# Re-homing of PSUM regions for the hidden-state transposes, the gated transposes and the second token embedding, with a reordered prologue and input loads

A Trainium2 kernel in raw Bass, reviewed for correctness before it was run.

## The reference

~~~python
import numpy as np
import jax
import jax.numpy as jnp
def _softmax(x, axis=-1):
    return jax.nn.softmax(x, axis=axis)
def _gelu(x):
    return jax.nn.gelu(x, approximate=True)
def _silu(x):
    return jax.nn.silu(x)
def _sigmoid(x):
    return jax.nn.sigmoid(x)
def _layernorm(x, axis=-1, eps=1e-05):
    m = jnp.mean(x, axis=axis, keepdims=True)
    v = jnp.var(x, axis=axis, keepdims=True)
    return (x - m) / jnp.sqrt(v + eps)
def _scatter_add(tgt, idx, src, axis=0):
    return tgt.at[idx].add(src)
def _segment_sum(src, seg, n):
    return jax.ops.segment_sum(src, seg, n)
kernel_name = 'mk_vit_tower_postln_d1_tok_img768_r4_9e89ca'
def setup_inputs(seed: int=0):
    np.random.seed(seed)
    _w = jnp.asarray
    def _rec_inputs():
        import jax
        import jax.numpy as jnp
        _rk = jax.random.key(seed)
        x = -0.00040386 + 0.999972 * jax.random.normal(jax.random.fold_in(_rk, 1), (32, 64, 64, 3), jnp.float32)
        return x
    x = _rec_inputs()
    def _L0_tok_setup():
        import jax, jax.numpy as jnp
        import numpy as np
        IMG = 64
        PATCH = 16
        C = 3
        D = 192
        NP_ = (IMG // PATCH) ** 2
        B = 64
        def _patchify(x):
            Bn, H, Wd, Cn = x.shape
            hp, wp = (H // PATCH, Wd // PATCH)
            x = x.reshape(Bn, hp, PATCH, wp, PATCH, Cn)
            x = x.transpose(0, 1, 3, 2, 4, 5)
            return x.reshape(Bn, hp * wp, PATCH * PATCH * Cn)
        key = jax.random.key(seed)
        k1, k2, k3 = jax.random.split(key, 3)
        x = jax.random.normal(k1, (B, IMG, IMG, C), dtype=jnp.float32)
        patch_dim = C * PATCH * PATCH
        W = jax.random.normal(k2, (patch_dim, D), dtype=jnp.float32) / np.sqrt(patch_dim)
        b = jnp.zeros((D,), dtype=jnp.float32)
        pos_emb = jax.random.normal(k3, (NP_, D), dtype=jnp.float32) * 0.02
        return {'x': x, 'W': W, 'b': b, 'pos_emb': pos_emb}
    _L0_tok_all = _L0_tok_setup()
    _L0_tok_in = {k: v for k, v in _L0_tok_all.items() if k in ('W', 'b', 'pos_emb')}
    del _L0_tok_all
    def _L0_attn_setup():
        import jax, jax.numpy as jnp
        import numpy as np
        EMBED_DIM = 192
        NUM_HEADS = 12
        HEAD_DIM = EMBED_DIM // NUM_HEADS
        SEG_LEN = 64
        DILATION = 1
        def _dilated_mask(seq_len):
            idx = jnp.arange(seq_len)
            seg_id = idx // SEG_LEN
            on_stride = idx % SEG_LEN % DILATION == 0
            valid = (seg_id[:, None] == seg_id[None, :]) & on_stride[:, None] & on_stride[None, :]
            return jnp.where(valid, 0.0, -jnp.inf).astype(jnp.float32)
        key = jax.random.key(seed)
        ks = jax.random.split(key, 9)
        B, S, E = (2, 512, EMBED_DIM)
        w = lambda k: jax.random.normal(k, (E, E), jnp.float32) * 0.02
        b = lambda k: jax.random.normal(k, (E,), jnp.float32) * 0.02
        return {'x': jax.random.normal(ks[0], (B, S, E), jnp.float32), 'Wq': w(ks[1]), 'bq': b(ks[2]), 'Wk': w(ks[3]), 'bk': b(ks[4]), 'Wv': w(ks[5]), 'bv': b(ks[6]), 'Wo': w(ks[7]), 'bo': b(ks[8])}
    _L0_attn_all = _L0_attn_setup()
    _L0_attn_in = {k: v for k, v in _L0_attn_all.items() if k in ('Wq', 'bq', 'Wk', 'bk', 'Wv', 'bv', 'Wo', 'bo')}
    del _L0_attn_all
    def _L0_ffn_setup():
        import jax, jax.numpy as jnp
        import numpy as np
        DIM = 192
        NUM_HEADS = 12
        HEAD_DIM = DIM // NUM_HEADS
        SCALE = HEAD_DIM ** (-0.5)
        NUM_EXPERTS = 8
        RANK = 16
        ALPHA = 32
        TOPK = 2
        SCALING = ALPHA / RANK
        B, S = (8, 256)
        key = jax.random.key(seed)
        ks = jax.random.split(key, 12)
        d, e, r = (DIM, NUM_EXPERTS, RANK)
        inp = {'x': jax.random.normal(ks[0], (B, S, d), jnp.float32), 'Wg': jax.random.normal(ks[1], (e, d), jnp.float32) * 0.02, 'bg': jax.random.normal(ks[2], (e,), jnp.float32) * 0.02, 'Wqkv': jax.random.normal(ks[3], (3 * d, d), jnp.float32) * 0.02, 'bqkv': jax.random.normal(ks[4], (3 * d,), jnp.float32) * 0.02, 'Wproj': jax.random.normal(ks[5], (d, d), jnp.float32) * 0.02, 'bproj': jax.random.normal(ks[6], (d,), jnp.float32) * 0.02, 'A': jax.random.normal(ks[7], (e, r, d), jnp.float32) * 0.05, 'ba': jax.random.normal(ks[8], (e, r), jnp.float32) * 0.02, 'Bm': jax.random.normal(ks[9], (e, 3 * d, r), jnp.float32) * 0.05, 'bb': jax.random.normal(ks[10], (e, 3 * d), jnp.float32) * 0.02}
        return inp
    _L0_ffn_all = _L0_ffn_setup()
    _L0_ffn_in = {k: v for k, v in _L0_ffn_all.items() if k in ('Wg', 'bg', 'Wqkv', 'bqkv', 'Wproj', 'bproj', 'A', 'ba', 'Bm', 'bb')}
    del _L0_ffn_all
    return {'x': x, 'L0_tok_W': _L0_tok_in['W'], 'L0_tok_b': _L0_tok_in['b'], 'L0_tok_pos_emb': _L0_tok_in['pos_emb'], 'L0_attn_Wq': _L0_attn_in['Wq'], 'L0_attn_bq': _L0_attn_in['bq'], 'L0_attn_Wk': _L0_attn_in['Wk'], 'L0_attn_bk': _L0_attn_in['bk'], 'L0_attn_Wv': _L0_attn_in['Wv'], 'L0_attn_bv': _L0_attn_in['bv'], 'L0_attn_Wo': _L0_attn_in['Wo'], 'L0_attn_bo': _L0_attn_in['bo'], 'L0_ffn_Wg': _L0_ffn_in['Wg'], 'L0_ffn_bg': _L0_ffn_in['bg'], 'L0_ffn_Wqkv': _L0_ffn_in['Wqkv'], 'L0_ffn_bqkv': _L0_ffn_in['bqkv'], 'L0_ffn_Wproj': _L0_ffn_in['Wproj'], 'L0_ffn_bproj': _L0_ffn_in['bproj'], 'L0_ffn_A': _L0_ffn_in['A'], 'L0_ffn_ba': _L0_ffn_in['ba'], 'L0_ffn_Bm': _L0_ffn_in['Bm'], 'L0_ffn_bb': _L0_ffn_in['bb']}
def reference(x, L0_tok_W, L0_tok_b, L0_tok_pos_emb, L0_attn_Wq, L0_attn_bq, L0_attn_Wk, L0_attn_bk, L0_attn_Wv, L0_attn_bv, L0_attn_Wo, L0_attn_bo, L0_ffn_Wg, L0_ffn_bg, L0_ffn_Wqkv, L0_ffn_bqkv, L0_ffn_Wproj, L0_ffn_bproj, L0_ffn_A, L0_ffn_ba, L0_ffn_Bm, L0_ffn_bb):
    import jax
    import jax.numpy as jnp
    def _L0_tok_ref(x, W, b, pos_emb):
        import jax, jax.numpy as jnp
        import numpy as np
        IMG = 64
        PATCH = 16
        C = 3
        D = 192
        NP_ = (IMG // PATCH) ** 2
        B = 64
        def _patchify(x):
            Bn, H, Wd, Cn = x.shape
            hp, wp = (H // PATCH, Wd // PATCH)
            x = x.reshape(Bn, hp, PATCH, wp, PATCH, Cn)
            x = x.transpose(0, 1, 3, 2, 4, 5)
            return x.reshape(Bn, hp * wp, PATCH * PATCH * Cn)
        patches = _patchify(x)
        proj = jnp.einsum('bnd,de->bne', patches, W) + b
        return proj + pos_emb[None, :, :]
    def _L0_attn_ref(x, Wq, bq, Wk, bk, Wv, bv, Wo, bo):
        import jax, jax.numpy as jnp
        import numpy as np
        EMBED_DIM = 192
        NUM_HEADS = 12
        HEAD_DIM = EMBED_DIM // NUM_HEADS
        SEG_LEN = 64
        DILATION = 1
        def _dilated_mask(seq_len):
            idx = jnp.arange(seq_len)
            seg_id = idx // SEG_LEN
            on_stride = idx % SEG_LEN % DILATION == 0
            valid = (seg_id[:, None] == seg_id[None, :]) & on_stride[:, None] & on_stride[None, :]
            return jnp.where(valid, 0.0, -jnp.inf).astype(jnp.float32)
        B, S, E = x.shape
        H, D = (NUM_HEADS, HEAD_DIM)
        def proj(W, b):
            return (x @ W.T + b).reshape(B, S, H, D).transpose(0, 2, 1, 3)
        q = proj(Wq, bq)
        k = proj(Wk, bk)
        v = proj(Wv, bv)
        mask = _dilated_mask(S)
        scores = jnp.einsum('bhqd,bhkd->bhqk', q, k) / jnp.sqrt(jnp.float32(D))
        attn = jax.nn.softmax(scores + mask, axis=-1)
        ctx = jnp.einsum('bhqk,bhkd->bhqd', attn, v)
        ctx = ctx.transpose(0, 2, 1, 3).reshape(B, S, E)
        return ctx @ Wo.T + bo
    def _L0_ffn_ref(x, Wg, bg, Wqkv, bqkv, Wproj, bproj, A, ba, Bm, bb):
        import jax, jax.numpy as jnp
        import numpy as np
        DIM = 192
        NUM_HEADS = 12
        HEAD_DIM = DIM // NUM_HEADS
        SCALE = HEAD_DIM ** (-0.5)
        NUM_EXPERTS = 8
        RANK = 16
        ALPHA = 32
        TOPK = 2
        SCALING = ALPHA / RANK
        B, S = (8, 256)
        b, s, d = x.shape
        t = b * s
        xf = x.reshape(t, d)
        probs = jax.nn.softmax(xf @ Wg.T + bg, axis=-1)
        top_w, top_idx = jax.lax.top_k(probs, TOPK)
        combine = jnp.zeros((t, NUM_EXPERTS), x.dtype).at[jnp.arange(t)[:, None], top_idx].add(top_w)
        h = jnp.einsum('td,erd->ter', xf, A) + ba
        hw = h * combine[:, :, None]
        delta = jnp.einsum('ter,eor->to', hw, Bm) + combine @ bb
        delta = delta * SCALING
        qkv = xf @ Wqkv.T + bqkv + delta
        qkv = qkv.reshape(b, s, 3, NUM_HEADS, HEAD_DIM)
        qkv = jnp.transpose(qkv, (2, 0, 3, 1, 4))
        q, k, v = (qkv[0], qkv[1], qkv[2])
        attn = jax.nn.softmax(jnp.einsum('bhsd,bhtd->bhst', q, k) * SCALE, axis=-1)
        out = jnp.einsum('bhst,bhtd->bhsd', attn, v)
        out = jnp.transpose(out, (0, 2, 1, 3)).reshape(b, s, d)
        return out @ Wproj.T + bproj
    h = _L0_tok_ref(x, L0_tok_W, L0_tok_b, L0_tok_pos_emb)
    h = _layernorm(h + _L0_attn_ref(h, L0_attn_Wq, L0_attn_bq, L0_attn_Wk, L0_attn_bk, L0_attn_Wv, L0_attn_bv, L0_attn_Wo, L0_attn_bo), axis=-1)
    h = _layernorm(h + _L0_ffn_ref(h, L0_ffn_Wg, L0_ffn_bg, L0_ffn_Wqkv, L0_ffn_bqkv, L0_ffn_Wproj, L0_ffn_bproj, L0_ffn_A, L0_ffn_ba, L0_ffn_Bm, L0_ffn_bb), axis=-1)
    return h
_drawn_inputs = setup_inputs
def setup_inputs(seed=0):
    import zlib
    import numpy as np
    out = dict(_drawn_inputs(seed))
    spreads = {'L0_tok_b': (0.0, 0.1)}
    factors = {'L0_tok_pos_emb': 2.804,
     'L0_attn_Wq': 8.0,
     'L0_attn_bq': 8.0,
     'L0_attn_Wk': 8.0,
     'L0_attn_bk': 64.0,
     'L0_attn_bv': 8.0,
     'L0_ffn_Wg': 8.0,
     'L0_ffn_bg': 8.0,
     'L0_ffn_Wqkv': 2.791,
     'L0_ffn_bqkv': 8.0,
     'L0_ffn_bproj': 10.948,
     'L0_ffn_A': 8.0,
     'L0_ffn_ba': 8.0,
     'L0_ffn_Bm': 8.0,
     'L0_ffn_bb': 8.0}
    for name, (base, spread) in spreads.items():
        noise = np.random.default_rng([zlib.crc32(name.encode()), seed]).standard_normal(out[name].shape)
        drawn = base * np.exp(spread * noise) if base else spread * noise
        out[name] = jnp.asarray(drawn.astype(out[name].dtype))
    for name, factor in factors.items():
        out[name] = (out[name] * factor).astype(out[name].dtype)
    return out
~~~

## The kernel before

This version passed the check below.

~~~python
from contextlib import ExitStack
import concourse.bass as bass
from concourse import mybir
F32 = mybir.dt.float32
ALU = mybir.AluOpType
ACT = mybir.ActivationFunctionType
AX_X = mybir.AxisListType.X
P = 128
IMAGES, SIDE, PATCH, CH = 32, 64, 16, 3
NTOK = (SIDE // PATCH) ** 2
D = 192
HEADS = 12
HD = D // HEADS
TOKENS = IMAGES * NTOK
TILES = TOKENS // P
UNITS = 2 * TILES
PIX = PATCH * PATCH * CH
FC = PIX // P
HALF = D // 2
ONE = HALF
PAIR = 2 * NTOK
PAIRS = P // PAIR
HA = P // HD
HB = HEADS - HA
DB = D - P
EXPERTS, RANK = 8, 16
ER = EXPERTS * RANK
LORA_SCALE = 2.0
ATT_SCALE = HD ** -0.5
EPS = 1e-5
HQ = P // PAIR
HC = HEADS // HQ
GC = 2 * P
K1C = 2 * P
WARM = 8
NEG = -3.0e38
TAKEN = -2.0e38
VC, OC = 3 * P, 3 * P + D
WC = OC + D
def stages_of(t):
    found = (("queries_keys", t), ("embed", t + 2), ("output", t - 2), ("gate", t + 1), ("turn_probs", t - 1),
             ("values", t), ("context", t - 1), ("scores", t), ("turn_gated", t + 1), ("turn_ctx", t - 1),
             ("turn_h", t + 2))
    first = {"gate": TILES, "turn_gated": TILES}
    last = {"embed": TILES}
    return [(stage, u) for stage, u in found if first.get(stage, 0) <= u < last.get(stage, UNITS)]
def tower(nc, xT_d, wtok_d, posb_d, w1_d, w2_d, gw_d, lb_d, out_d):
    with ExitStack() as ctx:
        def sb(name, shape):
            return ctx.enter_context(nc.sbuf_tensor(name, shape, F32))
        def bank(name):
            return ctx.enter_context(nc.psum_tensor(name, [P, 512], F32))
        def sem(name):
            return ctx.enter_context(nc.semaphore(name))
        xT = sb("xT", [P, TILES, FC, P])
        wtok = sb("wtok", [P, FC, D])
        posb = sb("posb", [P, 2, D])
        pos = sb("pos", [P, D])
        w1 = sb("w1", [ONE + 1, 2, WC])
        w2 = sb("w2", [HALF + EXPERTS, 2, WC])
        gw = sb("gw", [ONE + 1, 2, ER + EXPERTS])
        lb = sb("lb", [P, 3 * P + D])
        idle = ctx.enter_context(nc.sbuf_tensor("idle", [P, 512], mybir.dt.bfloat16))
        ident = sb("ident", [P, P])
        head_mask = sb("head_mask", [P, HA])
        first = sb("first", [P, 2])
        second = sb("second", [P, 2])
        minus_half = sb("minus_half", [P, 1])
        h = sb("h", [P, UNITS + TILES, D])
        hT = sb("hT", [HALF + EXPERTS, UNITS, 2, P])
        q1 = sb("q1", [P, UNITS, P])
        q2 = sb("q2", [DB, UNITS, P])
        k2 = sb("k2", [DB, UNITS, P])
        kxa = sb("kxa", [P, 2, HA, P])
        kxb = sb("kxb", [DB, 2, HB, P])
        vx = sb("vx", [P, 2, PAIRS, HC, HQ, HD + 1])
        lo = sb("lo", [P, UNITS, HEADS, NTOK])
        sc = sb("sc", [P, UNITS, HEADS, NTOK])
        top = sb("top", [P, UNITS, HEADS])
        rden = sb("rden", [P, UNITS, HEADS])
        ex = sb("ex", [P, UNITS, HEADS, NTOK])
        prob = sb("prob", [P, UNITS, HEADS, 2, NTOK])
        probT = sb("probT", [P, UNITS, HC, P])
        cx = sb("cx", [P, UNITS, D])
        cxT = sb("cxT", [ONE + 1, UNITS, 2, P])
        y = sb("y", [P, UNITS, D])
        st = sb("st", [P, UNITS, 6])
        mv = sb("mv", [P, UNITS, 2])
        veps = sb("veps", [P, UNITS, 1])
        rstd = sb("rstd", [P, UNITS, 1])
        lg = sb("lg", [P, TILES, 2 * EXPERTS])
        t8 = sb("t8", [P, TILES, 8])
        rep = sb("rep", [P, TILES, 8])
        zap = sb("zap", [P, TILES, 2 * EXPERTS])
        chosen = sb("chosen", [P, TILES, EXPERTS])
        nmax = sb("nmax", [P, TILES, 1])
        ge = sb("ge", [P, TILES, EXPERTS])
        gsum = sb("gsum", [P, TILES, 1])
        grec = sb("grec", [P, TILES, 1])
        comb = sb("comb", [P, TILES, EXPERTS])
        hw = sb("hw", [P, TILES, EXPERTS, RANK])
        hwT = sb("hwT", [P, TILES, P])
        QK, V, S, PT, CX, T, Y, G = [bank("ps_" + n) for n in ("qk", "v", "s", "pt", "cx", "t", "y", "g")]
        x_in = [sem(f"x_in{g}") for g in range(TILES)]
        x_in0b, wtok_in0b = sem("x_in0b"), sem("wtok_in0b")
        wtok_in, posb_in, w1_in, w2_in, gw_in, lb_in = [
            sem(n) for n in ("wtok_in", "posb_in", "w1_in", "w2_in", "gw_in", "lb_in")]
        zero_id, ident_ok, hmask_ok, ones_ok, zero_v, pads_ok, pos_ok, half_ok = [
            sem(n) for n in ("zero_id", "ident_ok", "hmask_ok", "ones_ok", "zero_v", "pads_ok", "pos_ok", "half_ok")]
        emb_ps, hT_ps, k1_ps, qk_ps, v_ps, s_ps, pT_ps, cx_ps, cT_ps, y_ps, g_ps, gT_ps = [
            sem(n) for n in ("emb_ps", "hT_ps", "k1_ps", "qk_ps", "v_ps", "s_ps", "pT_ps", "cx_ps", "cT_ps", "y_ps",
                             "g_ps", "gT_ps")]
        hT_ok, k2_ok, q_ok, v_ok, lo_ok, ex_ok, pa_ok, pT_ok, cT_ok, ge_ok, gT_ok = [
            sem(n) for n in ("hT_ok", "k2_ok", "q_ok", "v_ok", "lo_ok", "ex_ok", "pa_ok", "pT_ok", "cT_ok",
                             "ge_ok", "gT_ok")]
        emb_ok, kxa_ok, sc_ok, top_ok, sub_ok, pb_ok, rden_ok, cx_ok, y_ok, st_ok, mv_ok, norm_ok = [
            sem(n) for n in ("emb_ok", "kxa_ok", "sc_ok", "top_ok", "sub_ok", "pb_ok",
                             "rden_ok", "cx_ok", "y_ok", "st_ok", "mv_ok", "norm_ok")]
        lg_ok, t8_ok, nmax_ok, rep_ok, zap_ok, chosen_ok, grec_ok, comb_ok, hw_ok = [
            sem(n) for n in ("lg_ok", "t8_ok", "nmax_ok", "rep_ok", "zap_ok", "chosen_ok", "grec_ok",
                             "comb_ok", "hw_ok")]
        kxb_ok, veps_ok, rstd_ok, power_ok = [sem(n) for n in ("kxb_ok", "veps_ok", "rstd_ok", "power_ok")]
        warm_ok = sem("warm_ok")
        out_done = sem("out_done")
        def v_part(m, a):
            return V[32 * m:32 * m + 32, 0:D].rearrange("p (c a d) -> p c a d", c=HC, a=HQ)[:, :, a, :]
        def score_part(i):
            return S[:, 0:HEADS * PAIR].rearrange("p (h i k) -> p h i k", h=HEADS, i=2)[:, :, i, :]
        block = ctx.enter_context(nc.Block())
        @block.sync
        def _(sp):
            for i in range(2):
                sp.dma_start(xT[:, 0, i * FC // 2:(i + 1) * FC // 2], xT_d[0, :, i * FC // 2:(i + 1) * FC // 2])\
                  .then_inc(x_in[0] if i == 0 else x_in0b, 16)
            sp.dma_start(w1[:], w1_d).then_inc(w1_in, 16)
            for g in range(1, TILES):
                sp.dma_start(xT[:, g], xT_d[g]).then_inc(x_in[g], 16)
            sp.dma_start(w2[:], w2_d).then_inc(w2_in, 16)
            for g in range(TILES):
                sp.wait_ge(norm_ok, TILES + g + 1)
                sp.dma_start(out_d[g * P:(g + 1) * P, :], h[:, UNITS + g]).then_inc(out_done, 16)
            sp.wait_ge(out_done, 16 * TILES)
        @block.gpsimd
        def _(pool):
            pool.memset(ident[:], 0.0).then_inc(zero_id, 1)
            pool.memset(head_mask[:], 1.0).then_inc(zero_id, 1)
            pool.wait_ge(zero_id, 1)
            pool.affine_select(out=ident[:], in_=ident[:], compare_op=ALU.not_equal, fill=1.0, base=0,
                               pattern=[[-1, P]], channel_multiplier=1).then_inc(ident_ok, 1)
            pool.wait_ge(zero_id, 2)
            pool.affine_select(out=head_mask[:], in_=head_mask[:], compare_op=ALU.is_ge, fill=0.0, base=0,
                               pattern=[[-HD, HA]], channel_multiplier=1).then_inc(hmask_ok, 1)
            pool.wait_ge(hmask_ok, 1)
            pool.affine_select(out=head_mask[:], in_=head_mask[:], compare_op=ALU.is_ge, fill=0.0, base=HD - 1,
                               pattern=[[HD, HA]], channel_multiplier=-1).then_inc(hmask_ok, 1)
            pool.memset(vx[:], 0.0).then_inc(zero_v, 1)
            pool.wait_ge(zero_v, 1)
            for a in range(HQ):
                pool.memset(vx[32 * a:32 * a + 32, :, :, :, a, HD:HD + 1].rearrange("p b m c o -> p (b m c) o"), 1.0)\
                    .then_inc(zero_v, 1)
            pool.wait_ge(zero_v, 1 + HQ)
            pool.memset(minus_half[:], -0.5).then_inc(power_ok, 1)
            pool.wait_ge(hmask_ok, 2)
            pool.wait_ge(power_ok, 1)
            def spread_keys(u):
                pool.wait_ge(k2_ok, u + 1)
                if u >= 2:
                    pool.wait_ge(s_ps, u - 1)
                pool.tensor_tensor(kxb[:, u % 2], k2[:, u].unsqueeze(1).to_broadcast([DB, HB, P]),
                                   head_mask[0:DB, 0:HB].unsqueeze(2).to_broadcast([DB, HB, P]),
                                   ALU.mult).then_inc(kxb_ok, 1)
            def deviation(u):
                pool.wait_ge(mv_ok, u + 1)
                pool.tensor_scalar(veps[:, u], mv[:, u, 1:2], EPS, None, ALU.add).then_inc(veps_ok, 1)
                pool.wait_ge(veps_ok, u + 1)
                pool.tensor_tensor(rstd[:, u], veps[:, u], minus_half[:], ALU.pow).then_inc(rstd_ok, 1)
            for t in range(UNITS + 2):
                if t < UNITS:
                    spread_keys(t)
                if t >= 2:
                    deviation(t - 2)
        @block.scalar
        def _(act):
            for i in range(2):
                act.dma_start(wtok[:, i * FC // 2:(i + 1) * FC // 2], wtok_d[:, i * FC // 2:(i + 1) * FC // 2])\
                   .then_inc(wtok_in if i == 0 else wtok_in0b, 16)
            act.dma_start(posb[:], posb_d).then_inc(posb_in, 16)
            act.dma_start(gw[:], gw_d).then_inc(gw_in, 16)
            act.dma_start(lb[:], lb_d).then_inc(lb_in, 16)
            def turned_h(u):
                act.wait_ge(hT_ps, u + 1)
                act.activation(hT[0:HALF, u], G[0:HALF, 0:2 * P].rearrange("p (c t) -> p c t", c=2),
                               ACT.Copy).then_inc(hT_ok, 1)
            def queries_keys(u):
                act.wait_ge(qk_ps, u + 1)
                act.activation(k2[:, u], QK[DB:P, P:2 * P], ACT.Copy).then_inc(k2_ok, 1)
                act.activation(q1[:, u], QK[:, 0:P], ACT.Copy)
                act.activation(q2[:, u], QK[0:DB, P:2 * P], ACT.Copy).then_inc(q_ok, 1)
            def values(u):
                act.wait_ge(v_ps, u + 1)
                act.wait_ge(zero_v, 1 + HQ)
                if u >= 2:
                    act.wait_ge(cx_ps, u - 1)
                for m in range(PAIRS):
                    for a in range(HQ):
                        last = act.activation(vx[32 * a:32 * a + 32, u % 2, m, :, a, 0:HD], v_part(m, a), ACT.Copy)
                last.then_inc(v_ok, 1)
            def low_scores(u):
                act.wait_ge(s_ps, u + 1)
                act.wait_ge(half_ok, 4)
                act.activation(lo[:, u], score_part(0), ACT.Copy, scale=first[:, 1:2]).then_inc(lo_ok, 1)
            def exps(u):
                act.wait_ge(sub_ok, u + 1)
                act.activation(ex[:, u], sc[:, u], ACT.Exp).then_inc(ex_ok, 1)
                act.wait_ge(ex_ok, u + 1)
                act.activation(prob[:, u, :, 0, :], ex[:, u], ACT.Copy, scale=first[:, 0:1]).then_inc(pa_ok, 1)
            def turned_probs(u):
                act.wait_ge(pT_ps, u + 1)
                act.activation(probT[:, u], PT[:, 0:HC * P].rearrange("p (c t) -> p c t", c=HC),
                               ACT.Copy).then_inc(pT_ok, 1)
            def turned_ctx(u):
                act.wait_ge(cT_ps, u + 1)
                act.activation(cxT[0:HALF, u], T[0:HALF, 0:2 * P].rearrange("p (c t) -> p c t", c=2),
                               ACT.Copy).then_inc(cT_ok, 1)
            def gate_exps(u):
                g = u - TILES
                act.wait_ge(nmax_ok, g + 1)
                act.activation(ge[:, g], lg[:, g, 0:EXPERTS], ACT.Exp, bias=nmax[:, g],
                               accum_out=gsum[:, g]).then_inc(ge_ok, 1)
            def turned_gated(u):
                g = u - TILES
                act.wait_ge(gT_ps, g + 1)
                act.wait_ge(cT_ps, u - 1)
                act.activation(hwT[:, g], T[:, GC:GC + P], ACT.Copy, scale=LORA_SCALE)
                act.activation(hT[HALF:HALF + EXPERTS, u, 0, :], T[0:EXPERTS, GC + P:GC + 2 * P], ACT.Copy,
                               scale=LORA_SCALE).then_inc(gT_ok, 1)
            turned_h(0)
            turned_h(1)
            for t in range(UNITS + 1):
                if t < UNITS:
                    queries_keys(t)
                if t >= 1:
                    turned_probs(t - 1)
                if TILES <= t + 1 < UNITS:
                    gate_exps(t + 1)
                if t < UNITS:
                    values(t)
                if t < UNITS:
                    low_scores(t)
                if TILES <= t + 1 < UNITS:
                    turned_gated(t + 1)
                if t >= 1:
                    turned_ctx(t - 1)
                if t + 2 < UNITS:
                    turned_h(t + 2)
                if t < UNITS:
                    exps(t)
        @block.vector
        def _(dve):
            def embedded(g):
                dve.wait_ge(pos_ok, 1)
                dve.wait_ge(emb_ps, g + 1)
                dve.tensor_tensor(h[:, g], Y[:, 0:D], pos[:], ALU.add).then_inc(emb_ok, 1)
            def spread_keys(u):
                dve.wait_ge(k1_ps, u + 1)
                if u >= 2:
                    dve.wait_ge(s_ps, u - 1)
                dve.tensor_tensor(kxa[:, u % 2], CX[:, K1C:K1C + P].unsqueeze(1).to_broadcast([P, HA, P]),
                                  head_mask[:].unsqueeze(2).to_broadcast([P, HA, P]),
                                  ALU.mult).then_inc(kxa_ok, 1)
            def scores(u):
                dve.wait_ge(lo_ok, u + 1)
                dve.scalar_tensor_tensor(out=sc[:, u], in0=score_part(1), scalar=second[:, 1:2], in1=lo[:, u],
                                         op0=ALU.mult, op1=ALU.add).then_inc(sc_ok, 1)
                dve.wait_ge(sc_ok, u + 1)
                dve.tensor_reduce(top[:, u], sc[:, u], AX_X, ALU.max).then_inc(top_ok, 1)
                dve.wait_ge(top_ok, u + 1)
                dve.tensor_tensor(sc[:, u], sc[:, u], top[:, u].unsqueeze(2).to_broadcast([P, HEADS, NTOK]),
                                  ALU.subtract).then_inc(sub_ok, 1)
            def probs(u):
                dve.wait_ge(ex_ok, u + 1)
                dve.tensor_scalar(prob[:, u, :, 1, :], ex[:, u], second[:, 0:1], None, ALU.mult).then_inc(pb_ok, 1)
            def ctx_part():
                return CX[:, 0:HEADS * (HD + 1)].rearrange("p (h d) -> p h d", h=HEADS)
            def denominators(u):
                dve.wait_ge(cx_ps, u + 1)
                dve.reciprocal(rden[:, u].unsqueeze(2), ctx_part()[:, :, HD:HD + 1]).then_inc(rden_ok, 1)
            def context(u):
                dve.wait_ge(rden_ok, u + 1)
                dve.tensor_tensor(cx[:, u].rearrange("p (h d) -> p h d", h=HEADS), ctx_part()[:, :, 0:HD],
                                  rden[:, u].unsqueeze(2).to_broadcast([P, HEADS, HD]),
                                  ALU.mult).then_inc(cx_ok, 1)
            def residual(u):
                dve.wait_ge(y_ps, u + 1)
                if u < TILES:
                    dve.wait_ge(emb_ok, u + 1)
                else:
                    dve.wait_ge(norm_ok, u - TILES + 1)
                dve.tensor_tensor(y[:, u], Y[:, 0:D], h[:, u], ALU.add).then_inc(y_ok, 1)
            def moments(u):
                dve.wait_ge(y_ok, u + 1)
                dve.bn_stats(st[:, u], y[:, u]).then_inc(st_ok, 1)
            def mean_variance(u):
                dve.wait_ge(st_ok, u + 1)
                dve.bn_aggr(mv[:, u], st[:, u]).then_inc(mv_ok, 1)
            def normed(u):
                dve.wait_ge(rstd_ok, u + 1)
                dve.tensor_scalar(h[:, u + TILES], y[:, u], mv[:, u, 0:1], rstd[:, u], ALU.subtract,
                                  ALU.mult).then_inc(norm_ok, 1)
            def greatest(u):
                g = u - TILES
                dve.wait_ge(pads_ok, 3)
                dve.wait_ge(g_ps, g + 1)
                dve.max(t8[:, g], G[:, ER:ER + EXPERTS]).then_inc(t8_ok, 1)
                dve.tensor_copy(lg[:, g, 0:EXPERTS], G[:, ER:ER + EXPERTS]).then_inc(lg_ok, 1)
            def two_greatest(u):
                g = u - TILES
                dve.wait_ge(t8_ok, g + 1)
                dve.wait_ge(lg_ok, g + 1)
                dve.tensor_scalar(nmax[:, g], t8[:, g, 0:1], -1.0, None, ALU.mult).then_inc(nmax_ok, 1)
                dve.tensor_copy(rep[:, g, 0:2], t8[:, g, 0:2]).then_inc(rep_ok, 1)
            def mark(u):
                g = u - TILES
                dve.wait_ge(rep_ok, g + 1)
                dve.match_replace(out=zap[:, g], in_to_replace=rep[:, g], in_values=lg[:, g],
                                  imm_value=TAKEN).then_inc(zap_ok, 1)
            def choose(u):
                g = u - TILES
                dve.wait_ge(zap_ok, g + 1)
                dve.tensor_tensor(chosen[:, g], zap[:, g, 0:EXPERTS], lg[:, g, 0:EXPERTS],
                                  ALU.not_equal).then_inc(chosen_ok, 1)
            def gate_sums(u):
                g = u - TILES
                dve.wait_ge(ge_ok, g + 1)
                dve.reciprocal(grec[:, g], gsum[:, g]).then_inc(grec_ok, 1)
            def weigh(u):
                g = u - TILES
                dve.wait_ge(grec_ok, g + 1)
                dve.wait_ge(chosen_ok, g + 1)
                dve.scalar_tensor_tensor(out=comb[:, g], in0=ge[:, g], scalar=grec[:, g], in1=chosen[:, g],
                                         op0=ALU.mult, op1=ALU.mult).then_inc(comb_ok, 1)
            def weighted(u):
                g = u - TILES
                dve.wait_ge(comb_ok, g + 1)
                dve.tensor_tensor(hw[:, g], G[:, 0:ER].rearrange("p (e r) -> p e r", e=EXPERTS),
                                  comb[:, g].unsqueeze(2).to_broadcast([P, EXPERTS, RANK]),
                                  ALU.mult).then_inc(hw_ok, 1)
            dve.memset(idle[:], 0.0).then_inc(warm_ok, 1)
            dve.memset(hT[ONE:ONE + 1, :, 1, :], 1.0).then_inc(ones_ok, 1)
            dve.memset(cxT[ONE:ONE + 1, :, 1, :], 1.0).then_inc(ones_ok, 1)
            dve.memset(lg[:], NEG).then_inc(pads_ok, 1)
            dve.memset(rep[:], NEG).then_inc(pads_ok, 1)
            dve.memset(zap[:], NEG).then_inc(pads_ok, 1)
            dve.wait_ge(posb_in, 16)
            dve.tensor_tensor(pos[:], posb[:, 0], posb[:, 1], ALU.add).then_inc(pos_ok, 1)
            embedded(0)
            dve.wait_ge(hmask_ok, 2)
            dve.tensor_reduce(first[:, 0:1], head_mask[:, 0:HA:2], AX_X, ALU.add).then_inc(half_ok, 1)
            dve.tensor_reduce(second[:, 0:1], head_mask[:, 1:HA:2], AX_X, ALU.add).then_inc(half_ok, 1)
            dve.wait_ge(half_ok, 2)
            dve.tensor_scalar(first[:, 1:2], first[:, 0:1], ATT_SCALE, None, ALU.mult).then_inc(half_ok, 1)
            dve.tensor_scalar(second[:, 1:2], second[:, 0:1], ATT_SCALE, None, ALU.mult).then_inc(half_ok, 1)
            embedded(1)
            for t in range(UNITS + 2):
                gated = TILES <= t + 1 < UNITS
                if t < UNITS:
                    spread_keys(t)
                if t + 2 < TILES:
                    embedded(t + 2)
                if t >= 2:
                    residual(t - 2)
                    moments(t - 2)
                if gated:
                    greatest(t + 1)
                    two_greatest(t + 1)
                if t >= 2:
                    mean_variance(t - 2)
                if gated:
                    mark(t + 1)
                    choose(t + 1)
                    gate_sums(t + 1)
                    weigh(t + 1)
                    weighted(t + 1)
                if 1 <= t <= UNITS:
                    denominators(t - 1)
                    context(t - 1)
                if t >= 2:
                    normed(t - 2)
                if t < UNITS:
                    scores(t)
                    probs(t)
        @block.tensor
        def _(pe):
            def embed(g):
                pe.wait_ge(x_in[g], 16)
                if g == 0:
                    pe.wait_ge(wtok_in, 16)
                else:
                    pe.wait_ge(emb_ok, g)
                for c in range(FC):
                    if g == 0 and c == FC // 2:
                        pe.wait_ge(x_in0b, 16)
                        pe.wait_ge(wtok_in0b, 16)
                    last = pe.matmul(Y[:, 0:D], xT[:, g, c, :], wtok[:, c, :], start=(c == 0), stop=(c == FC - 1))
                last.then_inc(emb_ps, 1)
            def turn_h(u):
                pe.wait_ge(ident_ok, 1)
                if u < TILES:
                    pe.wait_ge(emb_ok, u + 1)
                else:
                    pe.wait_ge(norm_ok, u - TILES + 1)
                if u > TILES:
                    pe.wait_ge(hw_ok, u - TILES)
                elif u >= 1:
                    pe.wait_ge(hT_ok, u)
                for c in range(2):
                    last = pe.transpose(G[0:HALF, c * P:(c + 1) * P], h[:, u, c * HALF:(c + 1) * HALF], ident[:])
                last.then_inc(hT_ps, 1)
            def gate(u):
                g = u - TILES
                pe.wait_ge(hT_ok, u + 1)
                if g == 0:
                    pe.wait_ge(gw_in, 16)
                for c, rows in enumerate((HALF, ONE + 1)):
                    last = pe.matmul(G[:, 0:ER + EXPERTS], hT[0:rows, u, c, :], gw[0:rows, c, :],
                                     start=(c == 0), stop=(c == 1))
                last.then_inc(g_ps, 1)
            def turn_gated(u):
                g = u - TILES
                pe.wait_ge(hw_ok, g + 1)
                pe.wait_ge(cT_ok, u - 2)
                pe.transpose(T[:, GC:GC + P], hw[:, g].rearrange("p e r -> p (e r)"), ident[:])
                pe.transpose(T[0:EXPERTS, GC + P:GC + 2 * P], comb[:, g], ident[:]).then_inc(gT_ps, 1)
            def projection(u):
                if u < TILES:
                    return [(w1[0:HALF, 0], hT[0:HALF, u, 0, :]), (w1[0:ONE + 1, 1], hT[0:ONE + 1, u, 1, :])]
                return [(w2[0:ONE + 1, 1], hT[0:ONE + 1, u, 1, :]),
                        (w2[0:HALF + EXPERTS, 0], hT[0:HALF + EXPERTS, u, 0, :]),
                        (lb[:], hwT[:, u - TILES, :])]
            def queries_keys(u):
                pe.wait_ge(hT_ok, u + 1)
                if u == 0:
                    pe.wait_ge(ones_ok, 2)
                    pe.wait_ge(w1_in, 16)
                if u == TILES:
                    pe.wait_ge(w2_in, 16)
                    pe.wait_ge(lb_in, 16)
                if u >= 2:
                    pe.wait_ge(cx_ok, u - 1)
                parts = projection(u)
                def block_of(out, j):
                    for i, (w, a) in enumerate(parts):
                        if u >= TILES and j == 1 and i == 1:
                            pe.wait_ge(gT_ok, u - TILES + 1)
                        last = pe.matmul(out, w[:, j * P:(j + 1) * P], a, start=(i == 0), stop=(i == len(parts) - 1))
                    return last
                block_of(CX[:, K1C:K1C + P], 1).then_inc(k1_ps, 1)
                if u >= 1:
                    pe.wait_ge(q_ok, u)
                block_of(QK[:, 0:P], 0)
                block_of(QK[:, P:2 * P], 2).then_inc(qk_ps, 1)
            def values(u):
                if u >= 1:
                    pe.wait_ge(v_ok, u)
                parts = projection(u)
                for i, (w, a) in enumerate(parts):
                    last = pe.matmul(V[:, 0:D], a, w[:, VC:VC + D], start=(i == 0), stop=(i == len(parts) - 1))
                last.then_inc(v_ps, 1)
            def scores(u):
                pe.wait_ge(q_ok, u + 1)
                pe.wait_ge(kxa_ok, u + 1)
                if u >= 1:
                    pe.wait_ge(sc_ok, u)
                for m in range(PAIRS):
                    r = slice(32 * m, 32 * m + 32)
                    pe.matmul(S[r, 0:HA * PAIR], q1[:, u, r], kxa[:, u % 2, :, r], start=True, stop=True)
                pe.wait_ge(kxb_ok, u + 1)
                for m in range(PAIRS):
                    r = slice(32 * m, 32 * m + 32)
                    last = pe.matmul(S[r, HA * PAIR:HEADS * PAIR], q2[:, u, r], kxb[:, u % 2, :, r],
                                     start=True, stop=True)
                last.then_inc(s_ps, 1)
            def turn_probs(u):
                pe.wait_ge(pa_ok, u + 1)
                pe.wait_ge(pb_ok, u + 1)
                if u >= 1:
                    pe.wait_ge(pT_ok, u)
                rows = prob[:, u].rearrange("p h i k -> p (h i k)")
                for c in range(HC):
                    last = pe.transpose(PT[:, c * P:(c + 1) * P], rows[:, c * P:(c + 1) * P], ident[:])
                last.then_inc(pT_ps, 1)
            def context(u):
                pe.wait_ge(pT_ok, u + 1)
                pe.wait_ge(v_ok, u + 1)
                pe.wait_ge(kxa_ok, min(u + 2, UNITS))
                for c in range(HC):
                    for m in range(PAIRS):
                        r = slice(32 * m, 32 * m + 32)
                        last = pe.matmul(CX[r, c * HQ * (HD + 1):(c + 1) * HQ * (HD + 1)], probT[:, u, c, r],
                                         vx[:, u % 2, m, c].rearrange("p a d -> p (a d)"), start=True, stop=True)
                last.then_inc(cx_ps, 1)
            def turn_ctx(u):
                pe.wait_ge(cx_ok, u + 1)
                if u >= 1:
                    pe.wait_ge(cT_ok, u)
                for c in range(2):
                    last = pe.transpose(T[0:HALF, c * P:(c + 1) * P], cx[:, u, c * HALF:(c + 1) * HALF], ident[:])
                last.then_inc(cT_ps, 1)
            def output(u):
                w = w1 if u < TILES else w2
                pe.wait_ge(cT_ok, u + 1)
                if u == 0:
                    pe.wait_ge(emb_ok, TILES)
                else:
                    pe.wait_ge(y_ok, u)
                for c, rows in enumerate((HALF, ONE + 1)):
                    last = pe.matmul(Y[:, 0:D], cxT[0:rows, u, c, :], w[0:rows, c, OC:OC + D],
                                     start=(c == 0), stop=(c == 1))
                last.then_inc(y_ps, 1)
            pe.wait_ge(warm_ok, 1)
            for _ in range(WARM):
                pe.matmul(S[:, 0:512], idle[:, 0:P], idle[:], start=True, stop=True)
            stages = {"embed": embed, "turn_h": turn_h, "gate": gate, "turn_gated": turn_gated,
                      "queries_keys": queries_keys, "values": values, "scores": scores, "turn_probs": turn_probs, "context": context,
                      "turn_ctx": turn_ctx, "output": output}
            for stage, u in [("embed", 0), ("turn_h", 0), ("embed", 1), ("turn_h", 1)]:
                stages[stage](u)
            for t in range(UNITS + 2):
                for stage, u in stages_of(t):
                    stages[stage](u)
def kernel(**inputs):
    import numpy as np
    import concourse.bacc as bacc
    from concourse.bass_utils import run_bass_kernel_spmd
    a = {k: np.asarray(v) for k, v in inputs.items()}
    side = SIDE // PATCH
    x = a["x"].reshape(IMAGES, side, PATCH, side, PATCH, CH).transpose(2, 4, 5, 0, 1, 3)
    xT = x.reshape(FC, P, TILES, P).transpose(2, 1, 0, 3)
    wtok = a["L0_tok_W"].reshape(FC, P, D).transpose(1, 0, 2)
    posb = np.stack([np.tile(a["L0_tok_pos_emb"], (P // NTOK, 1)), np.broadcast_to(a["L0_tok_b"], (P, D))], 1)
    def columns(q, k, v, o):
        return np.concatenate([q[:P], k[:P], q[P:], k[P:], v, o], 0)
    def chunks(w, bias, rows):
        out = np.zeros((rows, 2, w.shape[0]), w.dtype)
        out[:HALF] = w.T.reshape(2, HALF, w.shape[0]).transpose(1, 0, 2)
        out[ONE, 1] = bias
        return out
    w1 = chunks(columns(*(a[f"L0_attn_W{n}"] for n in "qkvo")),
                columns(*(a[f"L0_attn_b{n}"] for n in "qkvo")), ONE + 1)
    wqkv, bqkv = a["L0_ffn_Wqkv"].reshape(3, D, D), a["L0_ffn_bqkv"].reshape(3, D)
    w2 = chunks(columns(*wqkv, a["L0_ffn_Wproj"]), columns(*bqkv, a["L0_ffn_bproj"]), HALF + EXPERTS)
    bb = a["L0_ffn_bb"].T.reshape(3, D, EXPERTS)
    w2[HALF:, 0, :OC] = np.concatenate([bb[0][:P], bb[1][:P], bb[0][P:], bb[1][P:], bb[2]], 0).T
    bm = a["L0_ffn_Bm"].transpose(1, 0, 2).reshape(3, D, ER)
    lb = np.concatenate([bm[0][:P], bm[1][:P], bm[0][P:], bm[1][P:], bm[2]], 0).T
    gw = chunks(np.concatenate([a["L0_ffn_A"].reshape(ER, D), a["L0_ffn_Wg"]], 0),
                np.concatenate([a["L0_ffn_ba"].reshape(ER), a["L0_ffn_bg"]], 0), ONE + 1)
    nc = bacc.Bacc("TRN2", target_bir_lowering=False, num_devices=1)
    arrays, args = {}, []
    for name, v in (("xT", xT), ("wtok", wtok), ("posb", posb), ("w1", w1), ("w2", w2), ("gw", gw), ("lb", lb)):
        v = np.ascontiguousarray(v)
        arrays[f"in_{name}"] = v
        args.append(nc.dram_tensor(f"in_{name}", v.shape, mybir.dt.from_np(v.dtype), kind="ExternalInput").ap())
    args.append(nc.dram_tensor("out_0", (TOKENS, D), F32, kind="ExternalOutput").ap())
    tower(nc, *args)
    r = run_bass_kernel_spmd(nc, [arrays], core_ids=[0])
    return r.results[0]["out_0"].reshape(IMAGES, NTOK, D)
~~~

## The change

The change moves the transposes of `h` from bank G to the upper half of bank T, and moves the gated LoRA transposes from T to G, where the gate matmul already lives. This frees the hidden-state transpose from the gate's use of G. For a faster start, the second embedding goes to bank V and the second hidden-state transpose goes to G, so neither waits for its predecessor to be evacuated. The `xT` tile for group 1 is also loaded ahead of `w1`, and both embeddings are issued before the first transpose.

~~~diff
--- before.py
+++ after.py
@@ -29,9 +29,9 @@
 ATT_SCALE = HD ** -0.5
 EPS = 1e-5
 HQ = P // PAIR
 HC = HEADS // HQ
-GC = 2 * P
+HC0 = 2 * P
 K1C = 2 * P
 WARM = 8
 NEG = -3.0e38
 TAKEN = -2.0e38
@@ -121,8 +121,12 @@
                              "comb_ok", "hw_ok")]
         kxb_ok, veps_ok, rstd_ok, power_ok = [sem(n) for n in ("kxb_ok", "veps_ok", "rstd_ok", "power_ok")]
         warm_ok = sem("warm_ok")
         out_done = sem("out_done")
+        def turning_bank(u):
+            return G if u == 1 else T
+        def embedding_bank(g):
+            return V if g == 1 else Y
         def v_part(m, a):
             return V[32 * m:32 * m + 32, 0:D].rearrange("p (c a d) -> p c a d", c=HC, a=HQ)[:, :, a, :]
         def score_part(i):
             return S[:, 0:HEADS * PAIR].rearrange("p (h i k) -> p h i k", h=HEADS, i=2)[:, :, i, :]
@@ -131,10 +135,11 @@
         def _(sp):
             for i in range(2):
                 sp.dma_start(xT[:, 0, i * FC // 2:(i + 1) * FC // 2], xT_d[0, :, i * FC // 2:(i + 1) * FC // 2])\
                   .then_inc(x_in[0] if i == 0 else x_in0b, 16)
+            sp.dma_start(xT[:, 1], xT_d[1]).then_inc(x_in[1], 16)
             sp.dma_start(w1[:], w1_d).then_inc(w1_in, 16)
-            for g in range(1, TILES):
+            for g in range(2, TILES):
                 sp.dma_start(xT[:, g], xT_d[g]).then_inc(x_in[g], 16)
             sp.dma_start(w2[:], w2_d).then_inc(w2_in, 16)
             for g in range(TILES):
                 sp.wait_ge(norm_ok, TILES + g + 1)
@@ -188,9 +193,9 @@
             act.dma_start(gw[:], gw_d).then_inc(gw_in, 16)
             act.dma_start(lb[:], lb_d).then_inc(lb_in, 16)
             def turned_h(u):
                 act.wait_ge(hT_ps, u + 1)
-                act.activation(hT[0:HALF, u], G[0:HALF, 0:2 * P].rearrange("p (c t) -> p c t", c=2),
+                act.activation(hT[0:HALF, u], turning_bank(u)[0:HALF, HC0:HC0 + 2 * P].rearrange("p (c t) -> p c t", c=2),
                                ACT.Copy).then_inc(hT_ok, 1)
             def queries_keys(u):
                 act.wait_ge(qk_ps, u + 1)
                 act.activation(k2[:, u], QK[DB:P, P:2 * P], ACT.Copy).then_inc(k2_ok, 1)
@@ -219,8 +224,10 @@
                 act.activation(probT[:, u], PT[:, 0:HC * P].rearrange("p (c t) -> p c t", c=HC),
                                ACT.Copy).then_inc(pT_ok, 1)
             def turned_ctx(u):
                 act.wait_ge(cT_ps, u + 1)
+                if u + 3 < UNITS:
+                    act.wait_ge(hT_ps, u + 4)
                 act.activation(cxT[0:HALF, u], T[0:HALF, 0:2 * P].rearrange("p (c t) -> p c t", c=2),
                                ACT.Copy).then_inc(cT_ok, 1)
             def gate_exps(u):
                 g = u - TILES
@@ -229,11 +236,10 @@
                                accum_out=gsum[:, g]).then_inc(ge_ok, 1)
             def turned_gated(u):
                 g = u - TILES
                 act.wait_ge(gT_ps, g + 1)
-                act.wait_ge(cT_ps, u - 1)
-                act.activation(hwT[:, g], T[:, GC:GC + P], ACT.Copy, scale=LORA_SCALE)
-                act.activation(hT[HALF:HALF + EXPERTS, u, 0, :], T[0:EXPERTS, GC + P:GC + 2 * P], ACT.Copy,
+                act.activation(hwT[:, g], G[:, 0:P], ACT.Copy, scale=LORA_SCALE)
+                act.activation(hT[HALF:HALF + EXPERTS, u, 0, :], G[0:EXPERTS, P:2 * P], ACT.Copy,
                                scale=LORA_SCALE).then_inc(gT_ok, 1)
             turned_h(0)
             turned_h(1)
             for t in range(UNITS + 1):
@@ -259,9 +265,9 @@
         def _(dve):
             def embedded(g):
                 dve.wait_ge(pos_ok, 1)
                 dve.wait_ge(emb_ps, g + 1)
-                dve.tensor_tensor(h[:, g], Y[:, 0:D], pos[:], ALU.add).then_inc(emb_ok, 1)
+                dve.tensor_tensor(h[:, g], embedding_bank(g)[:, 0:D], pos[:], ALU.add).then_inc(emb_ok, 1)
             def spread_keys(u):
                 dve.wait_ge(k1_ps, u + 1)
                 if u >= 2:
                     dve.wait_ge(s_ps, u - 1)
@@ -394,44 +400,45 @@
             def embed(g):
                 pe.wait_ge(x_in[g], 16)
                 if g == 0:
                     pe.wait_ge(wtok_in, 16)
-                else:
+                if g >= 2:
                     pe.wait_ge(emb_ok, g)
                 for c in range(FC):
                     if g == 0 and c == FC // 2:
                         pe.wait_ge(x_in0b, 16)
                         pe.wait_ge(wtok_in0b, 16)
-                    last = pe.matmul(Y[:, 0:D], xT[:, g, c, :], wtok[:, c, :], start=(c == 0), stop=(c == FC - 1))
+                    last = pe.matmul(embedding_bank(g)[:, 0:D], xT[:, g, c, :], wtok[:, c, :], start=(c == 0), stop=(c == FC - 1))
                 last.then_inc(emb_ps, 1)
             def turn_h(u):
                 pe.wait_ge(ident_ok, 1)
                 if u < TILES:
                     pe.wait_ge(emb_ok, u + 1)
                 else:
                     pe.wait_ge(norm_ok, u - TILES + 1)
-                if u > TILES:
-                    pe.wait_ge(hw_ok, u - TILES)
-                elif u >= 1:
+                if u >= 2:
                     pe.wait_ge(hT_ok, u)
+                if u >= 4:
+                    pe.wait_ge(cT_ok, u - 3)
                 for c in range(2):
-                    last = pe.transpose(G[0:HALF, c * P:(c + 1) * P], h[:, u, c * HALF:(c + 1) * HALF], ident[:])
+                    last = pe.transpose(turning_bank(u)[0:HALF, HC0 + c * P:HC0 + (c + 1) * P], h[:, u, c * HALF:(c + 1) * HALF], ident[:])
                 last.then_inc(hT_ps, 1)
             def gate(u):
                 g = u - TILES
                 pe.wait_ge(hT_ok, u + 1)
                 if g == 0:
                     pe.wait_ge(gw_in, 16)
+                else:
+                    pe.wait_ge(gT_ok, g)
                 for c, rows in enumerate((HALF, ONE + 1)):
                     last = pe.matmul(G[:, 0:ER + EXPERTS], hT[0:rows, u, c, :], gw[0:rows, c, :],
                                      start=(c == 0), stop=(c == 1))
                 last.then_inc(g_ps, 1)
             def turn_gated(u):
                 g = u - TILES
                 pe.wait_ge(hw_ok, g + 1)
-                pe.wait_ge(cT_ok, u - 2)
-                pe.transpose(T[:, GC:GC + P], hw[:, g].rearrange("p e r -> p (e r)"), ident[:])
-                pe.transpose(T[0:EXPERTS, GC + P:GC + 2 * P], comb[:, g], ident[:]).then_inc(gT_ps, 1)
+                pe.transpose(G[:, 0:P], hw[:, g].rearrange("p e r -> p (e r)"), ident[:])
+                pe.transpose(G[0:EXPERTS, P:2 * P], comb[:, g], ident[:]).then_inc(gT_ps, 1)
             def projection(u):
                 if u < TILES:
                     return [(w1[0:HALF, 0], hT[0:HALF, u, 0, :]), (w1[0:ONE + 1, 1], hT[0:ONE + 1, u, 1, :])]
                 return [(w2[0:ONE + 1, 1], hT[0:ONE + 1, u, 1, :]),
@@ -461,8 +468,10 @@
                 block_of(QK[:, P:2 * P], 2).then_inc(qk_ps, 1)
             def values(u):
                 if u >= 1:
                     pe.wait_ge(v_ok, u)
+                else:
+                    pe.wait_ge(emb_ok, 2)
                 parts = projection(u)
                 for i, (w, a) in enumerate(parts):
                     last = pe.matmul(V[:, 0:D], a, w[:, VC:VC + D], start=(i == 0), stop=(i == len(parts) - 1))
                 last.then_inc(v_ps, 1)
@@ -502,8 +511,9 @@
             def turn_ctx(u):
                 pe.wait_ge(cx_ok, u + 1)
                 if u >= 1:
                     pe.wait_ge(cT_ok, u)
+                pe.wait_ge(hT_ok, min(u + 3, UNITS))
                 for c in range(2):
                     last = pe.transpose(T[0:HALF, c * P:(c + 1) * P], cx[:, u, c * HALF:(c + 1) * HALF], ident[:])
                 last.then_inc(cT_ps, 1)
             def output(u):
@@ -522,9 +532,9 @@
                 pe.matmul(S[:, 0:512], idle[:, 0:P], idle[:], start=True, stop=True)
             stages = {"embed": embed, "turn_h": turn_h, "gate": gate, "turn_gated": turn_gated,
                       "queries_keys": queries_keys, "values": values, "scores": scores, "turn_probs": turn_probs, "context": context,
                       "turn_ctx": turn_ctx, "output": output}
-            for stage, u in [("embed", 0), ("turn_h", 0), ("embed", 1), ("turn_h", 1)]:
+            for stage, u in [("embed", 0), ("embed", 1), ("turn_h", 0), ("turn_h", 1)]:
                 stages[stage](u)
             for t in range(UNITS + 2):
                 for stage, u in stages_of(t):
                     stages[stage](u)
~~~

## The check

The check is the build for the chip, then a run in the instruction-level simulator with its race detector on. The run must end, and the outputs must be finite and agree with the reference within bounds. The ways it can end:

A. it passes
B. a data race: two accesses to the same memory (SBUF, PSUM or DRAM) that nothing orders, a PSUM bank conflict among them
C. a semaphore race: a wait that different increments can meet, or an increment or clear that is not ordered with a wait and can change what the wait sees
D. deadlock or hang: instructions wait on each other for ever, whether the build finds the cycle, the simulator stops, or the run times out
E. NaN or inf turns up in an output or on the way
F. wrong values: finite, but they differ from the reference by more than the check allows
G. a read of memory that was never written or still holds another tile's data, or an access out of bounds
H. the build refuses the kernel: no space, an operand or instruction that the hardware rules do not allow, or a check of the builder such as low-precision accumulation
I. the chip stops the program with an error

## The review, before the run

The main risk is PE touching a bank while ACT or DVE reads it. The Trainium skill's page "PSUM — Partial Sum Buffer" counts disjoint columns of one bank and quadrant as a collision, so each bank is traced as a whole.

**Bank T** now holds `turn_ctx(u)` in columns 0:256 and `turn_h(u)`, u≠1, in 256:512. In trip t, PE issues `turn_ctx(t-1)` and then `turn_h(t+2)`. ACT reads them in the same order.
- ACT must not read the ctx half while PE writes the other half. `act.wait_ge(hT_ps, u + 4)` in `turned_ctx` with u=t-1 requires t+3 transposes, which includes `turn_h(t+2)`. For u≥5 no `turn_h(u+3)` exists, and `u + 3 < UNITS` drops the wait.
- The next PE write is `turn_ctx(t)`. It waits `cT_ok ≥ t` and `hT_ok ≥ min(t+3, 8)`, so both ACT reads of trip t are finished.
- `turn_h(u)` waits `hT_ok ≥ u` and, from u=4, `cT_ok ≥ u-3`. Both cover every earlier ACT read.
- Start: `turn_h(0)` uses T, `turn_h(1)` uses G, and `turn_h(2)` waits `hT_ok ≥ 2`. `turn_ctx(0)` waits `hT_ok ≥ 3`. `turn_h(3)` waits `hT_ok ≥ 3`, and `turned_ctx(0)` waits `hT_ps ≥ 4`.
- End: `turn_ctx(5..7)` wait `hT_ok ≥ 8`, which the eighth `turned_h` supplies.

**Bank G** holds the `turn_h(1)` result, the gate output and the gated transposes.
- `gate(4)` waits `hT_ok ≥ 5`, so the read by `turned_h(1)` is long over.
- `turn_gated` overwrites columns 0:256, which include the logits at 128:136. It waits `hw_ok ≥ g+1`. That follows `weighted`, which follows `comb`, `chosen`, `zap`, `rep`, `t8` and `lg`, so all DVE reads of G are over.
- `gate(u)` for g≥1 waits `gT_ok ≥ g`, after ACT's second read of the previous gated transposes. `queries_keys(t)` already waited for the same count.
- The removed `cT_ps` and `cT_ok` waits in the gated stages guarded only T.

**Banks V and Y.** `embed(1)` writes V, which nothing used before. `values(0)` waits `emb_ok ≥ 2`, after DVE's read in `embedded(1)`. `embed(2)` and `embed(3)` wait `emb_ok ≥ 2` and `≥ 3`, so Y is drained. `output(0)` still waits `emb_ok ≥ 4`. `embed(1)` inherits both `wtok` waits from `embed(0)` through PE order.

**Deadlock.** The tightest new wait is `turned_ctx(t-1)` on `turn_h(t+2)`.
- That transpose needs `norm_ok ≥ t-1`, from `normed(t-2)`, which DVE runs before `scores(t)`.
- `normed(t-2)` needs `output(t-2)`, `context(t-1)`, Pool's `deviation(t-2)` and, when gated, `gate_exps(t+1)`. All precede `turned_ctx(t-1)` on their engines or do not depend on it.
- `turn_h(t+2)` needs only `turned_ctx(t-2)`. ACT's next step, `turned_h(t+2)`, already had the same `hT_ps` wait, so no cycle is added.
- In the prologue, `embed(0)` and `embed(1)` need only DMAs. DVE then gives `emb_ok` 1 and 2, and both transposes proceed.

**Semaphores.** Each changed counter has one incrementing engine and one increment per unit. `x_in[1]` is loaded once, and the remaining loop is `range(2, TILES)`.

**Written bits.** Every transpose overwrites and nothing accumulates across stages. The gate group opens with `start` and closes before `turn_gated`. By the same page, a later start clears bits and leaves data, so the other half of T survives. The old kernel shared T between two transposes in the same way.

**Shapes and names.** `HC0 + 2 * P` is 512, exactly the bank width. Every use of `GC` is gone. `turning_bank` and `embedding_bank` are defined after the banks. Writer and reader select the same bank and columns.

**Numerics.** The operands and arithmetic are unchanged.

The place that deserves the least trust is the sharing of T between `turn_ctx` and `turn_h`. The counts above close it for every trip.

A 93%, B 3%, C 0.5%, D 1.5%, E 0.3%, F 0.7%, G 0.5%, H 0.4%, I 0.1%

Forecast: A

## The result

The version passed the check.

## Which parts matter

Each of these was run through the same check:

- the change without its part at lines 135 to 223 (from `sp.dma_start(w1[:], w1_d).then_inc(w1_in, 16)`) of the kernel before: read memory that it had not written, or went out of bounds ("RuntimeError: Attempt to read data for psum tensor ps_g (id: 8) accessed memory that's uninitialized")
- the change without its part at lines 398 to 417 (from `else:`) of the kernel before: read memory that it had not written, or went out of bounds ("RuntimeError: Attempt to read data for psum tensor ps_v (id: 2) accessed memory that's uninitialized")

## Why

The version passed, so the build, the race detector and the value comparison all accepted it. The two runs with a part left out show, for the transposes of `h` and for the second embedding, that writer and reader have to move together. The orderings below come from counting waits.

**Writer and reader of a moved region.** PE transposes `h` into `turning_bank(u)` at `HC0`, and ACT reads `turning_bank(u)[0:HALF, HC0:HC0 + 2 * P]`.
- The run without the part at lines 135 to 223 put back ACT's read of `G[0:HALF, 0:2 * P]`. `turn_h(0)` had written T by then, and `turn_h(1)` writes only columns 256 to 511 of G. The simulator stopped on `ps_g` as uninitialized.
- The run without the part at lines 398 to 417 put PE's embedding of tile 1 back in Y, while DVE still read `embedding_bank(g)[:, 0:D]`, which is V for g=1. That part also returned PE's transposes of `h` to columns 0 to 255 of G, but the run stopped on `ps_v`.

Both runs failed on memory that had never been written, so neither reached a question of ordering.

**Bank T, shared by `turn_ctx` and `turn_h`.** In trip t, PE writes `turn_ctx(t-1)` to columns 0 to 255 and then `turn_h(t+2)` to columns 256 to 511. Both outputs occupy partitions 0 to 95. No wait in `turn_h(t+2)` holds PE until ACT has read the ctx half, since `cT_ok` is required only to t-1.

ACT is therefore the side that waits. `act.wait_ge(hT_ps, u + 4)` with u=t-1 requires t+3 transposes, which includes `turn_h(t+2)`. A count of `u + 3` would let ACT read one half while PE writes the other, and nothing would order the two. That is a bank conflict by count; not run. The guard `if u + 3 < UNITS` is needed too: at u=5 the wait would ask for 9 when only 8 increments exist, and ACT would stop for ever (not run).

**No deadlock from that wait.** On PE, `turn_ctx(t-1)` precedes `turn_h(t+2)`, which precedes trip t+1. On ACT, `turned_ctx(t-1)` precedes `turned_h(t+2)`. ACT holds `cT_ok` at t-1 until `turn_h(t+2)` is done. From unit 4 on, that transpose asks for `cT_ok` of t-1 and `norm_ok` of t-1. The latter needs `output(t-2)`, which also asks for `cT_ok` of t-1. A wait for `cT_ok` of t there would have closed a cycle.

**Bank G.** `turn_gated` now overwrites columns 0 to 255, where the gate output sits. `pe.wait_ge(hw_ok, g + 1)` comes after `weighted`, DVE's last read of that output. `gate(u)` for g≥1 waits for `gT_ok` of g, after ACT's copies out of G.

**Bank V.** `values(0)` waits for `emb_ok` of 2, after DVE has drained tile 1.

**Waits that repeat an earlier order.**
- Before `values(0)`, PE has already waited for `emb_ok` of 2 in `turn_h(1)` and in `embed(2)`.
- Before `gate(u)` with g≥1, `queries_keys(u-1)` has waited for the same `gT_ok`.
- From u=4, `turn_h(u)` comes after `turn_ctx(u-3)`, which already waits for `cT_ok` of u-3 and `hT_ok` of u.

Dropping one of these alone should change nothing by this count; not run.

The evidence does not settle which individual wait is indispensable, because no run removed only a wait. It also does not show whether the new layout is faster.

## On a chip

The page "PSUM — Partial Sum Buffer" of the Trainium skill says the chip does not arbitrate when two engines touch one bank and quadrant at once: it reports an error and can return wrong data. The safety of T on a chip therefore rests on the same semaphore counts that the simulator accepted. No run on a chip is shown, and neither is a timing of the new prologue.

## The review in hindsight

The forecast of A was right. The deciding step was to treat T as one bank rather than two column ranges, and to find that `act.wait_ge(hT_ps, u + 4)` orders the ctx read after the `turn_h` write. The review then traced the `norm_ok` that this transpose waits for, and found that of the context copies the transpose needs only `turned_ctx(t-2)`; together these rule out the cycle the new wait could have made.

One claim was broader than its support. "Every transpose overwrites" was stated flatly, while the page says so regardless of the `first_mm` flag only for transposes of 1- or 2-byte elements; these are fp32, and the flag they carry is not shown. The firmer ground was in the kernel before: it passed while transposing fp32 repeatedly into the same places in G and T.

The match of writer and reader banks got a single line near the end. Both runs with a part left out failed exactly there, so that line deserved its own check of each pair. The outcome of the review was not affected.

## What to carry to other kernels

When a PSUM result moves to another bank, list every writer and reader and check that all of them moved. In both runs here where one side stayed behind, the simulator stopped on an unwritten read. When two results share a bank, order their accesses by bank and quadrant, since the skill's PSUM page counts disjoint columns as a collision. If the reader is made to wait for the neighbour's write, check that this write does not itself need that reader's increment, and that the count stays within the increments that exist.
